# A change to a kernel

A Trainium2 kernel in raw Bass. Each change is traced through the code before it is run; then its result is given, and at the end why.

## The inputs

From the reference program:

~~~python
kernel_name = 'mk_decoder_preln_d1_seqx_r8_2ab280'
~~~

The reference program's inputs, by name, type and shape:

~~~text
x: float32 [8, 256, 128]
ctx_1024: float32 [8, 512, 128]
L0_attn_norm_scale: float32 [128]
L0_attn_wq: float32 [128, 16, 64]
L0_attn_wk: float32 [128, 16, 64]
L0_attn_wv: float32 [128, 16, 64]
L0_attn_w_out: float32 [16, 64, 128]
L0_attn_b_out: float32 [128]
L0_xattn_Wk: float32 [128, 128]
L0_xattn_Wv: float32 [128, 128]
L0_xattn_bv: float32 [128]
L0_xattn_Wq: float32 [128, 128]
L0_xattn_bq: float32 [128]
L0_xattn_Wo: float32 [128, 128]
L0_xattn_bo: float32 [128]
L0_ffn_w1: float32 [512, 128]
L0_ffn_b1: float32 [512]
L0_ffn_w2: float32 [128, 512]
L0_ffn_b2: float32 [128]
~~~

## The kernel

This version passes the check below. Parts that the changes do not touch are left out, as marked.

~~~python
from contextlib import ExitStack
import concourse.bass as bass
from concourse import mybir
F32 = mybir.dt.float32
F32R = mybir.dt.float32r
F16 = mybir.dt.float16
ALU = mybir.AluOpType
ACT = mybir.ActivationFunctionType
X_AXIS = mybir.AxisListType.X
P = 128
LN_EPS = 1e-5
RMS_EPS = 1e-6
QUANT_EPS = 1e-8
ROUND = 1.5 * 2.0**23
HALF_BASE = 1024.0
ROUND_HALF = ROUND + 0x6400
PLACE = {(0, 0): "W2", (0, 1): "TC", (1, 0): "W1", (2, 0): "W3", (2, 1): "TX", (3, 0): "QX", (3, 1): "TH",
         (4, 0): "SX0", (4, 1): "PX0", (5, 0): "SX1", (5, 1): "PX1", (6, 0): "UX", (6, 1): "OX", (7, 0): "V0"}
PAIRS_PER_BATCH = 8
PREPARE = ["TH", "V0"]
OWN = ["W1", "W2", "W3"]
AFTER_LAST = ["UX", "OX"]
LAST_PLACE = {k: t for k, t in PLACE.items() if t not in [*PREPARE, *AFTER_LAST]}
LAST_PLACE[7, 0] = "TL"
LAST_PLACE |= {(PAIRS_PER_BATCH, n): t for n, t in enumerate(AFTER_LAST)}
PLACES = {"first": {k: t for k, t in PLACE.items() if t in [*PREPARE, *OWN]}, "mid": PLACE, "last": LAST_PLACE}
PLACES["first"].pop((0, 0))
PLACES["first"] |= {(3, 0): "XW", (5, 0): "XE"}
TASKS = {kind: [places[k] for k in sorted(places)] for kind, places in PLACES.items()}
TASKS["start"] = [*PREPARE, "V2"]
PAIRED = ["TC", "TH", "TX", "QX", "TL", "XW"]
def decoder_layer(nc, x, ctx_in, norm_scale, wq, wk, wv, w_out, b_out, xWk, xWv, xbv, xWq, xbq,
                  xWo, xbo, w1, b1, w2, b2, out):
    B, S, D = x.shape
    H, E = wq.shape[1], wq.shape[2]
    SC = ctx_in.shape[1]
    F = w1.shape[0]
    QT = S // P
    CT = SC // P
    FT = F // P
    PAIRS = H // 2
    NT = B * QT
    assert D == P and 2 * E == P and PAIRS == PAIRS_PER_BATCH and QT == 2 and CT == 4 and B == 8 and FT == 4
    ASCALE = float(E) ** -0.5
    XSCALE = float(D) ** -0.5
    CHUNKS = NT // 4
    LAST = B - 1
    def before(kind, b, counted):
        per = {k: sum(t in counted for t in tasks) for k, tasks in TASKS.items()}
        if kind == "start":
            return 0
        if kind == "first":
            return per["start"]
        if kind == "mid":
            return b * per["mid"] + (per["start"] + per["first"] - per["mid"])
        before_last = per["start"] + per["first"] + (LAST - 1) * per["mid"]
        return before_last if kind == "last" else before_last + per["last"]
    def side_before(kind, b):
        return before(kind, b, [*PREPARE, *LAST_PLACE.values(), "XW", "XE", "V2"])
    def side_index(kind, b, task):
        return side_before(kind, b) + TASKS[kind].index(task)
    def pair_index(kind, b, task):
        return before(kind, b, PAIRED) + [t for t in TASKS[kind] if t in PAIRED].index(task)
    def wait(eng, sem, value):
        if isinstance(value, int) and value <= 0:
            return
        eng.wait_ge(sem, value)
    with ExitStack() as ctx:
        def sb(name, shape, dt=F32):
            return ctx.enter_context(nc.sbuf_tensor(name, shape, dt))
        def bank(name):
            return ctx.enter_context(nc.psum_tensor(name, [P, 512], F32))
        def sem(name):
            return ctx.enter_context(nc.semaphore(name))
# ... lines 75 to 121 left out
        pT = sb("pT", [P, 4, QT, S])
# ... lines 123 to 140 left out
        w1_sb = sb("w1_sb", [P, FT, D])
        w2_sb = sb("w2_sb", [P, F])
        b1_sb = sb("b1_sb", [P, FT])
        b2_sb = sb("b2_sb", [P, 1])
        w_abs = sb("w_abs", [P, FT + 1])
        w_s = sb("w_s", [P, FT + 1])
        w_inv = sb("w_inv", [P, FT + 1])
        w_t = sb("w_t", [P, 2 * F])
        w1_q = sb("w1_q", [P, FT, D], F16)
        w2_q = sb("w2_q", [P, FT, P], F16)
# ... lines 151 to 171 left out
        turned_bank = bank("turned_bank")
        q_banks = [bank("q_bank0"), bank("q_bank1")]
# ... lines 174 to 189 left out
        load_ffn = sem("load_ffn")
# ... lines 191 to 212 left out
        prob_done = sem("prob_done")
        pT_raw = sem("pT_raw")
        pT_done = sem("pT_done")
# ... lines 216 to 229 left out
        w_abs_done = sem("w_abs_done")
        w_s_done = sem("w_s_done")
        w_inv_done = sem("w_inv_done")
# ... lines 233 to 242 left out
        w_t_done = sem("w_t_done")
        w_q_done = sem("w_q_done")
# ... lines 245 to 280 left out
        def by_act(n, c):
            return c == FT - 1 or (c == FT - 2 and n % 2 == 1)
        def over_batches(eng, step):
            for j in range(PAIRS):
                step("first", 0, 0, -1, j)
            with eng.Fori(0, (B - 2) // 2) as i:
                for j in range(PAIRS):
                    step("mid", i * 2 + 1, 1, i, j)
                for j in range(PAIRS):
                    step("mid", i * 2 + 2, 0, i, j)
            for j in range(PAIRS):
                step("last", LAST, LAST % 2, (LAST - 1) // 2, j)
        def ahead(kind, j, pairs):
            return not (kind == "last" and j + pairs >= PAIRS)
        def side_at(kind, j, place):
            return PLACES[kind].get((j, place))
        block = ctx.enter_context(nc.Block())
        @block.sync
        def _(sp):
            def load_rows(b, parity):
                wait(sp, xn1_done, b - 1)
                wait(sp, xb_done, b - 1)
                sp.dma_start(x_sb[:, parity], x[bass.ds(b, 1)].rearrange("a (t p) d -> p (a t) d", p=P)
                             ).then_inc(load_x[parity], 16)
            def load_context(b, parity):
                wait(sp, ln_stats[2], b - 1)
                sp.dma_start(c_sb[:, parity], ctx_in[bass.ds(b, 1)].rearrange("a (t p) d -> p (a t) d", p=P)
                             ).then_inc(load_c[parity], 16)
            load_rows(0, 0)
            for half in range(2):
                cols = slice(half * 512, half * 512 + 512)
                sp.dma_start(wq_sb[:, cols], wq.rearrange("d h e -> d (h e)")[:, cols]).then_inc(load_wq[half], 16)
                sp.dma_start(wv_sb[:, cols], wv.rearrange("d h e -> d (h e)")[:, cols]).then_inc(load_wv[half], 16)
            load_rows(1, 1)
            sp.dma_start(wo_sb[:], w_out.rearrange("h e d -> (h e) d").rearrange("(j p) d -> p j d", p=P)
                          ).then_inc(load_wo, 16)
            for dst, src in ((xwq_sb, xWq), (xwk_sb, xWk), (xwv_sb, xWv), (xwo_sb, xWo)):
                sp.dma_start(dst[:], src).then_inc(load_cross, 16)
            for dst, src in ((xbq_sb, xbq), (xbv_sb, xbv)):
                sp.dma_start(dst[:], src.rearrange("(p a) -> p a", a=1)).then_inc(load_cross, 16)
            for dst, src in ((xbo_row, xbo), (bout_row, b_out)):
                sp.dma_start(dst[:], src.rearrange("(a d) -> a d", a=1).to_broadcast([P, D])).then_inc(load_cross, 16)
            load_context(0, 0)
            load_context(1, 1)
            sp.dma_start(w1_sb[:], w1.rearrange("(p c) d -> p c d", c=FT)).then_inc(load_ffn, 16)
            sp.dma_start(w2_sb[:], w2).then_inc(load_ffn, 16)
            sp.dma_start(b1_sb[:], b1.rearrange("(p c) -> p c", c=FT)).then_inc(load_ffn, 16)
            sp.dma_start(b2_sb[:], b2.rearrange("(p a) -> p a", a=1)).then_inc(load_ffn, 16)
            load_rows(2, 0)
            with sp.Fori(1, B // 2 - 1) as i:
                load_context(i * 2, 0)
                load_rows(i * 2 + 1, 1)
                load_context(i * 2 + 1, 1)
                load_rows(i * 2 + 2, 0)
            load_context(B - 2, 0)
            load_rows(B - 1, 1)
            load_context(B - 1, 1)
            out_v = out.rearrange("b (t p) d -> p (b t) d", p=P)
            for n in range(CHUNKS):
                sp.wait_ge(y_done, n + 1)
                sp.dma_start(out_v[:, 4 * n:4 * (n + 1), :], y_sb[:, n]).then_inc(stored, 16)
            sp.wait_ge(stored, 16 * CHUNKS)
        @block.tensor
        def _(pe):
            def three_passes(dst, lhs_hi, lhs_lo, rhs_hi, rhs_lo):
                nc.tensor.matmul(dst, lhs_hi, rhs_hi, start=True, stop=False)
                nc.tensor.matmul(dst, lhs_hi, rhs_lo, start=False, stop=False)
                return nc.tensor.matmul(dst, lhs_lo, rhs_hi, start=False, stop=True)
            def project_qk(pair, hp, bank):
                for n in range(2):
                    last = three_passes(bank[:, n * S:(n + 1) * S], wqk_hi[:, n, pair, :], wqk_lo[:, n, pair, :],
                                        ht_hi[:, hp], ht_lo[:, hp])
                last.then_inc(q_raw, 1)
            def scores(parity, banks=score_bank):
                for t in range(QT):
                    for n, (query, key) in enumerate(((q_hi, q_hi), (q_hi, q_lo), (q_lo, q_hi))):
                        for r in range(2):
                            rows = slice(r * E, (r + 1) * E)
                            last = nc.tensor.matmul(banks[r][:, t * S:(t + 1) * S],
                                                    query[rows, parity, 0, t * P:(t + 1) * P], key[rows, parity, 1, :],
                                                    start=(n == 0), stop=(n == 2))
                            if t == QT - 1 and n == 2:
                                last.then_inc(score_raw, 1)
            def turn_probs(slot):
                for kt in range(QT):
                    for t in range(QT):
                        last = nc.tensor.transpose(turned_bank[:, kt * S + t * P:kt * S + (t + 1) * P],
                                                   prob[:, slot, t, kt * P:(kt + 1) * P], ident[:])
                last.then_inc(pT_raw, 1)
            def values(pair, slots, vp):
                for kt in range(QT):
                    for r in range(2):
                        h = 2 * pair + r
                        last = nc.tensor.matmul(o_bank[r * E:(r + 1) * E, 0:S], v_sb[:, vp, kt, h * E:(h + 1) * E],
                                                pT[:, slots[r], kt, :], start=(kt == 0), stop=(kt == QT - 1))
                last.then_inc(o_raw, 1)
            def project_out(pair):
                for t in range(QT):
                    last = nc.tensor.matmul(acc_bank[:, t * D:(t + 1) * D], oT[:, pair % 2, t * P:(t + 1) * P],
                                            wo_sb[:, pair, :], start=(pair == 0 and t == 0),
                                            stop=(pair == PAIRS - 1), skip_group_check=True)
                if pair == PAIRS - 1:
                    last.then_inc(acc_raw, 1)
            def side(kind, b, p, i, task):
                wait(pe, side_free, side_index(kind, b, task))
                if task == "TH":
                    pe.wait_ge(xn1_done, b + 2)
                    for t in range(QT):
                        last = nc.tensor.transpose(side_bank[:, t * P:(t + 1) * P], xn1[:, t, :], ident[:])
                elif task == "XW":
                    pe.wait_ge(load_cross, 16 * 8)
                    nc.tensor.matmul(side_bank[:, 0:D], xwq_sb[:], xwk_sb[:], start=True, stop=True)
                    nc.tensor.matmul(side_bank[:, D:D + 1], xwk_sb[:], xbq_sb[:], start=True, stop=True)
                    last = nc.tensor.transpose(side_bank[:, 2 * D:3 * D], xwo_sb[:], ident[:])
                elif task == "XE":
                    pe.wait_ge(bv_wide_done, 1)
                    pe.wait_ge(xw_done, 2)
# ... lines 398 to 420 left out
                elif task[:2] == "PX":
                    for kt in range(CT):
                        last = nc.tensor.transpose(side_bank[:, kt * P:(kt + 1) * P],
                                                   x_prob[:, int(task[2]), kt * P:(kt + 1) * P], ident[:])
                elif task[:2] == "UX":
                    for kt in range(CT):
                        last = nc.tensor.matmul(side_bank[:, 0:S], c_sb[:, p, kt, :],
                                                x_pT[:, kt].rearrange("p t q -> p (t q)"),
                                                start=(kt == 0), stop=(kt == CT - 1))
                else:
                    for t in range(QT):
                        last = nc.tensor.matmul(side_bank[:, t * D:(t + 1) * D], uT[:, t * P:(t + 1) * P], e_sb[:],
                                                start=True, stop=True)
                last.then_inc(side_full, 1)
            def step(kind, b, parity, i, j):
                g = b * PAIRS + j
                more_q, more_scores, cross = ahead(kind, j, 3), ahead(kind, j, 2), kind != "first"
                if kind == "first" and j == 1:
                    pe.wait_ge(wqk_lo_done, 4)
                if more_q:
                    project_qk((j + 3) % PAIRS, parity if j < PAIRS - 3 else 1 - parity, q_banks[(j + 3) % 2])
                if task := side_at(kind, j, 0):
                    side(kind, b, 1 - parity, i, task)
                if cross and j == 1:
                    pe.wait_ge(o_done, g - 1)
                    project_out(PAIRS - 1)
                if more_scores:
                    pe.wait_ge(q_lo_done, g + 3)
                    pe.wait_ge(exp_done, 2 if kind == "first" and j == 0 else 2 * g + 4)
                    scores(j % 2)
                pe.wait_ge(prob_done, 2 * g + 1)
                wait(pe, pT_done, 2 * g)
                turn_probs(2 * j % 8)
                if not (kind == "first" and j < 1):
                    wait(pe, o_done, g - 1)
                if j != 1 and not (kind == "first" and j < 2):
                    if j == 2:
                        wait(pe, x1_done, b)
                    if kind == "first" and j == 2:
                        pe.wait_ge(load_wo, 16)
                    project_out((j - 2) % PAIRS)
                if task := side_at(kind, j, 1):
                    side(kind, b, 1 - parity, i, task)
                if not (kind == "first" and j < 1):
                    if j == 1:
                        pe.wait_ge(side_free, side_index(kind, b, "W1"))
                    slot = 2 * (j - 1) % 4
                    values((j - 1) % PAIRS, (slot, slot + 1), 1 - parity if j == 0 else parity)
                pe.wait_ge(prob_done, 2 * g + 2)
                pe.wait_ge(pT_done, 2 * g + 1)
                turn_probs(2 * j % 8 + 1)
            def keep_warm(count, lhs, rhs, dst):
                for _ in range(count):
                    nc.tensor.matmul(dst, lhs, rhs, start=True, stop=True)
            pe.wait_ge(consts, 1)
            keep_warm(12, ident[:], ident[:], score_bank[0][:, 0:P])
            side("start", -1, 0, 0, "TH")
            pe.wait_ge(side_free, 1)
            pe.wait_ge(wqk_lo_done, 2)
            project_qk(0, 0, q_banks[0])
            project_qk(1, 0, q_banks[1])
            project_qk(2, 0, turned_bank)
            side("start", -1, 0, 0, "V0")
            pe.wait_ge(q_lo_done, 1)
            scores(0)
            pe.wait_ge(q_lo_done, 2)
            scores(1, (o_bank, acc_bank))
            side("start", -1, 0, 0, "V2")
            over_batches(pe, step)
            pe.wait_ge(pT_done, B * H)
            pe.wait_ge(o_done, B * PAIRS - 1)
            values(PAIRS - 1, (2, 3), LAST % 2)
# ... lines 493 to 497 left out
            def turn_rows(dst, first, count):
                for t in range(count):
                    last = nc.tensor.transpose(dst[:, t * P:(t + 1) * P], xn3_all[:, first + t, :], ident[:])
                last.then_inc(xr_raw, 1)
# ... lines 502 to 512 left out
            for t in range(QT):
# ... lines 514 to 516 left out
                three_passes(score_bank[t][:], qx_hi[:, rows], qx_lo[:, rows], cT_hi[:], cT_lo[:]).then_inc(last_sx_raw, 1)
            pe.wait_ge(w_q_done, 2)
            for c in range(FT):
                nc.tensor.transpose(wq_bank[:, c * P:(c + 1) * P], w1_q[:, c, :], ident16[:])
# ... lines 521 to 540 left out
            def spread_max(n, dst):
                pe.wait_ge(fmax_done, n + 1)
                nc.tensor.matmul(dst, fmax[:, n:n + 1].to_broadcast([P, P]), ident[:], start=True, stop=True
                                 ).then_inc(gmax_raw, 1)
# ... lines 545 to 550 left out
            for n in range(CHUNKS):
                pe.wait_ge((xq_even, xq_odd)[n % 2], n // 2 + 1)
                for c in range(FT):
                    m = n * FT + c
                    if m == 2:
                        pe.wait_ge(xr_done, 5)
                    wait(pe, h_done, m - 3)
                    nc.tensor.matmul(h_banks[c][:], w1_qT[:, c, :], x_qT[:, n * 512:(n + 1) * 512],
                                     start=True, stop=True).then_inc(h_raw, 1)
                    if m >= 4:
                        keep_warm(1, w1_qT[:, c, :], x_qT[:, n * 512:(n + 1) * 512], side_bank[:])
# ... lines 562 to 565 left out
            def turn_back(n):
                pe.wait_ge(yT_done, n + 1)
                wait(pe, y_done, n - 1)
                for k in range(4):
                    last = nc.tensor.transpose(y_banks[n % 2][:, k * P:(k + 1) * P],
                                               xrT[:, (4 * n + k) * P:(4 * n + k + 1) * P], ident[:])
                last.then_inc(y_raw, 1)
            tiles_of = {True: 0, False: 0}
            for n in range(CHUNKS):
                wait(pe, yT_done, n - 1)
                for c in range(FT):
                    tiles_of[by_act(n, c)] += 1
                    pe.wait_ge(hq_act if by_act(n, c) else hq_dve, tiles_of[by_act(n, c)])
                    last = nc.tensor.matmul(yT_banks[n % 2][:], w2_qT[:, c, :], h_q[:, c, n * 512:(n + 1) * 512],
                                            start=(c == 0), stop=(c == FT - 1))
# ... lines 581 to 585 left out
        def _(act):
            def copy(dst, src, **kw):
                return nc.scalar.activation(dst, src, ACT.Copy, **kw)
            def split_hi(parity, bank):
                return copy(q_hi[:, parity].rearrange("p r q -> p (r q)"), bank[:]).then_inc(q_hi_done, 1)
            def exps(r, slot, banks=score_bank):
                for t in range(QT):
                    last = nc.scalar.activation(prob[:, slot, t, :], banks[r][:, t * S:(t + 1) * S], ACT.Exp,
                                                bias=negmax[:, slot, t:t + 1], scale=1.0,
                                                accum_out=rowsum[:, slot, t:t + 1])
                last.then_inc(exp_done, 1)
# ... lines 597 to 625 left out
            def step(kind, b, parity, i, j):
                g = b * PAIRS + j
                more_scores = ahead(kind, j, 2)
                if ahead(kind, j, 3):
                    act.wait_ge(q_raw, g + 4)
                    split_hi((j + 3) % 2, q_banks[(j + 3) % 2])
                if task := side_at(kind, j, 0):
                    side(kind, b, 1 - parity, task)
                if more_scores:
                    act.wait_ge(max_done, 2 * g + 5)
                    exps(0, (2 * j + 4) % 8)
                if task := side_at(kind, j, 1):
                    side(kind, b, 1 - parity, task)
                if more_scores:
                    act.wait_ge(max_done, 2 * g + 6)
                    exps(1, (2 * j + 5) % 8)
                if not (kind == "first" and j < 1):
                    act.wait_ge(o_raw, g)
                    copy(oT[:, (j - 1) % 2], o_bank[:, 0:S]).then_inc(o_done, 1)
                if kind == "last" and j == 1:
                    act.wait_ge(w_inv_done, 1)
                    for c in range(FT):
                        copy(w_t[:, c * D:(c + 1) * D], w1_sb[:, c, :], bias=ROUND, scale=w_inv[:, c:c + 1])
                    copy(w_t[:, F:2 * F], w2_sb[:], bias=ROUND, scale=w_inv[:, FT:FT + 1]).then_inc(w_t_done, 1)
            def load_keys(half):
                cols = slice(half * 512, half * 512 + 512)
                act.dma_start(wk_sb[:, cols], wk.rearrange("d h e -> d (h e)")[:, cols]).then_inc(load_wk[half], 16)
# ... lines 653 to 655 left out
            def weights_hi(n, half):
                copy(wqk_hi[:, n, 4 * half:4 * half + 4, :],
                     (wq_sb, wk_sb)[n][:, half * 512:half * 512 + 512].rearrange("p (j d) -> p j d", d=P),
                     scale=(ASCALE, 1.0)[n]).then_inc(wqk_hi_done, 1)
            def values_hi(half):
                cols = slice(half * 512, half * 512 + 512)
                act.wait_ge(load_wv[half], 16)
                copy(wv_hi[:, cols], wv_sb[:, cols]).then_inc(wv_hi_done, 1)
# ... lines 664 to 697 left out
            def keep_rows(src, first, count, value):
                act.wait_ge(xr_raw, value)
                nc.scalar.activation(xrT[:, first * P:(first + count) * P], src[:, 0:count * P], ACT.Relu
                                     ).then_inc(xr_done, 1)
# ... lines 702 to 739 left out
                act.wait_ge(yT_raw, n + 1)
                nc.scalar.activation(xrT[:, n * 512:(n + 1) * 512], yT_banks[n % 2][:], ACT.Identity,
                                     bias=b2_scaled[:], scale=s2_col[:]).then_inc(yT_done, 1)
        @block.vector
        def _(dve):
            def subtract(dst, whole, hi):
                return nc.vector.tensor_tensor(dst, whole, hi.bitcast(F32), ALU.subtract)
            def split_lo(parity, bank):
                subtract(q_lo[:, parity].rearrange("p r q -> p (r q)"), bank[:],
                         q_hi[:, parity].rearrange("p r q -> p (r q)")).then_inc(q_lo_done, 1)
            def maxima(r, slot, banks=score_bank):
                nc.vector.tensor_reduce(negmax[:, slot], banks[r][:].rearrange("p (t k) -> p t k", k=S), X_AXIS,
                                        ALU.max, negate=True).then_inc(max_done, 1)
            def invert_sums(slot):
                nc.vector.reciprocal(rinv[:, slot], rowsum[:, slot]).then_inc(rinv_done, 1)
            def keep_turned(slot):
                nc.vector.tensor_copy(pT[:, slot].rearrange("p k q -> p (k q)"), turned_bank[:]).then_inc(pT_done, 1)
            def statistics(k, src, n):
                for t in range(QT):
                    last = nc.vector.bn_stats(stats[k][:, t, :], src[t])
                last.then_inc(ln_stats[k], 1)
                dve.wait_ge(ln_stats[k], n)
            def aggregate(k, n, mul, add):
                for t in range(QT):
                    last = nc.vector.bn_aggr(mv[k][:, t, :], stats[k][:, t, :])
                last.then_inc(ln_mv[k], 1)
                dve.wait_ge(ln_mv[k], n)
                nc.vector.tensor_scalar(veps[k][:], mv[k][:, :, 1], mul, add, ALU.mult, ALU.add).then_inc(ln_veps[k], 1)
            FIRST_NORM = (1.0 + RMS_EPS, RMS_EPS * LN_EPS)
            PLAIN_NORM = (1.0, LN_EPS)
            def normalise(k, dst, src, n, done):
                dve.wait_ge(ln_rstd[k], n)
                for t in range(QT):
                    last = nc.vector.tensor_scalar(dst[t], src[t], mv[k][:, t, 0:1], rstd[k][:, t:t + 1],
                                                   ALU.subtract, ALU.mult)
                last.then_inc(done, 1)
            def tiles(t3):
                return [t3[:, t, :] for t in range(QT)]
            def batch_tiles(rows, b):
                return [rows[:, bass.ds((b - 1) * QT + t, 1), :].rearrange("p a d -> p (a d)") for t in range(QT)]
            def x2_of(b):
                return batch_tiles(x2_all, b)
            def residual(b, p):
                wait(dve, x1b_done, b - 1)
                dve.wait_ge(acc_raw, b)
                dve.wait_ge(xb_done, b)
                nc.vector.tensor_tensor(x1_sb[:], acc_bank[:, 0:S].rearrange("p (t d) -> p t d", d=D), xb_sb[:, p],
                                        ALU.add).then_inc(x1_done, 1)
                dve.wait_ge(x1_done, b)
                statistics(1, tiles(x1_sb), b)
            def side(kind, b, p, task):
                n = side_index(kind, b, task)
                if task in PAIRED:
# ... lines 793 to 796 left out
                    elif task == "XW":
                        nc.vector.scalar_tensor_tensor(out=c_lo[:], in0=side_bank[:, 0:D], scalar=XSCALE,
                                                       in1=c_hi[:].bitcast(F32), op0=ALU.mult, op1=ALU.subtract
                                                       ).then_inc(xw_done, 1)
                        nc.vector.tensor_scalar(qx_bias[:], side_bank[:, D:D + 1], XSCALE, None, ALU.mult).then_inc(xw_done, 1)
                        last = nc.vector.tensor_copy(xwoT[:], side_bank[:, 2 * D:3 * D])
                    elif task in ("TC", "TL"):
# ... lines 804 to 806 left out
                    else:
                        last = nc.vector.scalar_tensor_tensor(out=qx_lo[:], in0=side_bank[:, 0:S], scalar=qx_bias[:],
                                                              in1=qx_hi[:].bitcast(F32), op0=ALU.add, op1=ALU.subtract)
                    last.then_inc(side_free, 1)
                elif task == "XE":
                    dve.wait_ge(side_full, n + 1)
                    nc.vector.tensor_tensor(xout_row[:], side_bank[:, D:2 * D], xbo_row[:], ALU.add).then_inc(e_done, 1)
                    nc.vector.tensor_copy(e_sb[:], side_bank[:, 0:D]).then_inc(side_free, 1)
                elif task[:2] == "SX":
                    dve.wait_ge(side_full, n + 1)
                    t = int(task[2])
                    nc.vector.tensor_reduce(x_negmax[:, t:t + 1], side_bank[:], X_AXIS, ALU.max, negate=True
                                            ).then_inc(x_max_done, 1)
                elif task == "PX1":
                    dve.wait_ge(side_free, n)
                    nc.vector.reciprocal(x_rinv[:], x_rowsum[:]).then_inc(x_rinv_done, 1)
                elif task == "OX":
                    dve.wait_ge(side_full, n + 1)
                    dve.wait_ge(x_rinv_done, b)
                    dve.wait_ge(x1b_done, b)
                    x2 = x2_of(b)
                    for t in range(QT):
                        last = nc.vector.scalar_tensor_tensor(
                            out=x2[t], in0=side_bank[:, t * D:(t + 1) * D], scalar=x_rinv[:, t:t + 1],
                            in1=x1b_sb[:, t, :], op0=ALU.mult, op1=ALU.add)
                    last.then_inc(side_free, 1)
            def cross_norm(b):
                rows = xn3_all[:, bass.ds((b - 1) * QT, QT), :]
                normalise(2, batch_tiles(xn3_all, b), x2_of(b), b, xn3_done)
                dve.wait_ge(xn3_done, b)
                nc.vector.tensor_reduce(max3[:, bass.ds(b - 1, 1)], rows.rearrange("p t d -> p (t d)"), X_AXIS, ALU.max
                                        ).then_inc(max3_done, 1)
            def weights(j):
                if j == 0:
                    dve.wait_ge(load_ffn, 16 * 4)
                    nc.vector.tensor_reduce(w_abs[:, 0:FT], w1_sb[:], X_AXIS, ALU.max, apply_absolute_value=True
                                            ).then_inc(w_abs_done, 1)
                    nc.vector.tensor_reduce(w_abs[:, FT:FT + 1], w2_sb[:], X_AXIS, ALU.max, apply_absolute_value=True
                                            ).then_inc(w_abs_done, 1)
                    dve.wait_ge(w_abs_done, 2)
                    nc.vector.tensor_scalar(w_s[:], w_abs[:], QUANT_EPS, 1.0 / 127.0, ALU.max, ALU.mult).then_inc(w_s_done, 1)
                    dve.wait_ge(w_s_done, 1)
                    nc.vector.reciprocal(w_inv[:], w_s[:]).then_inc(w_inv_done, 1)
                elif j == 3:
                    dve.wait_ge(w_t_done, 1)
                    nc.vector.tensor_scalar(w1_q[:].rearrange("p c d -> p (c d)"), w_t[:, 0:F], ROUND, None, ALU.subtract
                                            ).then_inc(w_q_done, 1)
                    nc.vector.tensor_scalar(w2_q[:], w_t[:, F:2 * F].rearrange("p (f c) -> p c f", c=FT), ROUND, None,
                                            ALU.subtract).then_inc(w_q_done, 1)
            def step(kind, b, parity, i, j):
                g = b * PAIRS + j
                prepare, cross = kind != "last", kind != "first"
                more_scores = ahead(kind, j, 2)
                if ahead(kind, j, 1):
                    dve.wait_ge(exp_done, 2 * g + 4)
                    invert_sums((2 * j + 3) % 8)
                if kind == "mid" and j == PAIRS - 1:
                    aggregate(2, b, *PLAIN_NORM)
                if prepare and j == 0:
                    dve.wait_ge(load_x[1 - parity], (i + 2) * 16)
                    statistics(0, tiles(x_sb[:, 1 - parity]), b + 2)
                if cross and j == 2:
                    normalise(1, tiles(xn2), tiles(x1_sb), b, xn2_done)
                if prepare and j == 3:
                    normalise(0, tiles(xn1), tiles(x_sb[:, 1 - parity]), b + 2, xn1_done)
                if task := side_at(kind, j, 0):
                    side(kind, b, 1 - parity, task)
                if cross and j == 1:
                    residual(b, 1 - parity)
                if more_scores:
                    dve.wait_ge(score_raw, 2 * g + 5)
                    maxima(0, (2 * j + 4) % 8)
                dve.wait_ge(pT_raw, 2 * g + 1)
                keep_turned(2 * j % 4)
                if more_scores:
                    dve.wait_ge(score_raw, 2 * g + 6)
                    maxima(1, (2 * j + 5) % 8)
                if prepare and j == 0:
                    aggregate(0, b + 2, *FIRST_NORM)
                if cross and j == 1:
                    aggregate(1, b, *PLAIN_NORM)
                if ahead(kind, j, 3):
                    dve.wait_ge(q_hi_done, g + 4)
                    split_lo((j + 3) % 2, q_banks[(j + 3) % 2])
                if task := side_at(kind, j, 1):
                    side(kind, b, 1 - parity, task)
                if kind == "mid" and j == PAIRS - 2:
                    dve.wait_ge(side_free, side_index(kind, b, "OX") + 1)
                if more_scores:
                    dve.wait_ge(exp_done, 2 * g + 5)
                    invert_sums((2 * j + 4) % 8)
                dve.wait_ge(pT_raw, 2 * g + 2)
                keep_turned(2 * j % 4 + 1)
                if kind == "mid" and j == PAIRS - 2:
                    statistics(2, x2_of(b), b)
                if kind == "mid" and j == PAIRS - 1:
                    cross_norm(b)
                if kind == "last":
                    weights(j)
            dve.wait_ge(load_x[0], 16)
            statistics(0, tiles(x_sb[:, 0]), 1)
            aggregate(0, 1, *FIRST_NORM)
            def weights_lo(n, half, order):
                dve.wait_ge(wqk_hi_done, order)
                pairs = slice(4 * half, 4 * half + 4)
                nc.vector.scalar_tensor_tensor(
                    out=wqk_lo[:, n, pairs, :],
                    in0=(wq_sb, wk_sb)[n][:, half * 512:half * 512 + 512].rearrange("p (j d) -> p j d", d=P),
                    scalar=(ASCALE, 1.0)[n], in1=wqk_hi[:, n, pairs, :].bitcast(F32), op0=ALU.mult, op1=ALU.subtract
                ).then_inc(wqk_lo_done, 1)
            weights_lo(1, 0, 1)
            normalise(0, tiles(xn1), tiles(x_sb[:, 0]), 1, xn1_done)
            weights_lo(0, 0, 2)
            side("start", -1, 0, "TH")
            def values_lo(half):
                cols = slice(half * 512, half * 512 + 512)
                dve.wait_ge(wv_hi_done, half + 1)
                subtract(wv_lo[:, cols], wv_sb[:, cols], wv_hi[:, cols]).then_inc(wv_done, 1)
            values_lo(0)
            dve.wait_ge(q_hi_done, 1)
            split_lo(0, q_banks[0])
            dve.wait_ge(q_hi_done, 2)
            split_lo(1, q_banks[1])
            weights_lo(1, 1, 3)
            for h in range(2):
                dve.wait_ge(score_raw, h + 1)
                maxima(h, h)
            dve.wait_ge(q_hi_done, 3)
            split_lo(0, turned_bank)
            dve.wait_ge(score_raw, 3)
            maxima(0, 2, (o_bank, acc_bank))
            dve.wait_ge(exp_done, 1)
            invert_sums(0)
            dve.wait_ge(score_raw, 4)
            maxima(1, 3, (o_bank, acc_bank))
            dve.wait_ge(exp_done, 2)
            invert_sums(1)
            weights_lo(0, 1, 4)
            dve.wait_ge(exp_done, 3)
            invert_sums(2)
            values_lo(1)
            over_batches(dve, step)
            residual(B, LAST % 2)
            aggregate(1, B, *PLAIN_NORM)
            normalise(1, tiles(xn2), tiles(x1_sb), B, xn2_done)
            side("last", LAST, 1 - LAST % 2, "OX")
            dve.wait_ge(last_xT_hi, 1)
            subtract(x2T_lo[:], acc_bank[:, 0:S], x2T_hi[:]).then_inc(last_xT_lo, 1)
            dve.wait_ge(side_free, side_index("last", LAST, "OX") + 1)
            statistics(2, x2_of(LAST), LAST)
            aggregate(2, LAST, *PLAIN_NORM)
            dve.wait_ge(last_qx_hi, 1)
            nc.vector.scalar_tensor_tensor(out=qx_lo[:], in0=o_bank[:, 0:S], scalar=qx_bias[:], in1=qx_hi[:].bitcast(F32),
                                           op0=ALU.add, op1=ALU.subtract).then_inc(last_qx_lo, 1)
            cross_norm(LAST)
            for t in range(QT):
                dve.wait_ge(last_sx_raw, t + 1)
                nc.vector.tensor_reduce(x_negmax[:, t:t + 1], score_bank[t][:], X_AXIS, ALU.max, negate=True
                                        ).then_inc(x_max_done, 1)
            dve.wait_ge(last_px_raw, 1)
            nc.vector.tensor_copy(x_pT[:, :, 0, :], pT_bank[0][:].rearrange("p (k q) -> p k q", q=P)).then_inc(last_px_even, 1)
            dve.wait_ge(last_exp_done, 2)
            nc.vector.reciprocal(x_rinv[:], x_rowsum[:]).then_inc(x_rinv_done, 1)
            dve.wait_ge(w_q_done, 2)
            nc.vector.tensor_reduce(w_sum[:, 0:FT], w1_q[:], X_AXIS, ALU.add).then_inc(w_sum_done, 1)
            nc.vector.tensor_reduce(w_sum[:, FT:FT + 1], w2_q[:].rearrange("p c f -> p (c f)"), X_AXIS, ALU.add
                                    ).then_inc(w_sum_done, 1)
            dve.wait_ge(w_sum_done, 2)
            nc.vector.tensor_scalar(w_off[:], w_sum[:], HALF_BASE, None, ALU.mult).then_inc(w_off_done, 1)
            nc.vector.tensor_tensor(b_w[:, 0:FT], b1_sb[:], w_inv[:, 0:FT], ALU.mult).then_inc(w_off_done, 1)
            nc.vector.tensor_tensor(b_w[:, FT:FT + 1], b2_sb[:], w_inv[:, FT:FT + 1], ALU.mult).then_inc(w_off_done, 1)
            dve.wait_ge(x_rinv_done, B)
            dve.wait_ge(x1b_done, B)
            for t, bank_o in enumerate((o_bank, acc_bank)):
                dve.wait_ge(last_ox_raw, t + 1)
                nc.vector.scalar_tensor_tensor(out=x2_of(B)[t], in0=bank_o[:, 0:D], scalar=x_rinv[:, t:t + 1],
                                               in1=x1b_sb[:, t, :], op0=ALU.mult, op1=ALU.add).then_inc(last_x2_done, 1)
            dve.wait_ge(last_x2_done, 2)
            statistics(2, x2_of(B), B)
            aggregate(2, B, *PLAIN_NORM)
            nc.vector.tensor_reduce(x2_top[:], x2_all[:, NT - QT:NT, :], X_AXIS, ALU.max).then_inc(x2_top_done, 1)
            dve.wait_ge(ln_rstd[2], B)
            dve.wait_ge(x2_top_done, 1)
            for t in range(QT):
                nc.vector.tensor_scalar(max3[:, LAST + t:LAST + t + 1], x2_top[:, t:t + 1], mv[2][:, t, 0:1],
                                        rstd[2][:, t:t + 1], ALU.subtract, ALU.mult).then_inc(max3_done, 1)
            def spread(n):
                dve.wait_ge(gmax_raw, n + 1)
                nc.vector.tensor_reduce(gmax[:, n:n + 1], acc_bank[:, (n + 1) * P:(n + 2) * P], X_AXIS, ALU.max
                                        ).then_inc(gmax_done, 1)
                dve.wait_ge(gmax_done, n + 1)
                nc.vector.tensor_scalar(s_act[:, n:n + 1], gmax[:, n:n + 1], QUANT_EPS, 1.0 / 255.0, ALU.max, ALU.mult
                                        ).then_inc(s_act_done, 1)
                dve.wait_ge(s_act_done, n + 1)
                nc.vector.reciprocal(s_inv[:, n:n + 1], s_act[:, n:n + 1]).then_inc(s_inv_done, 1)
                dve.wait_ge(s_inv_done, n + 1)
            def bias_columns(n, cols, done):
                nc.vector.tensor_scalar(b_t[:, cols], b_w[:, cols], s_inv[:, n:n + 1], ROUND, ALU.mult, ALU.add
                                        ).then_inc(b_t_done, 1)
                dve.wait_ge(b_t_done, n + 1)
                nc.vector.scalar_tensor_tensor(out=b_col[:, cols], in0=b_t[:, cols], scalar=ROUND, in1=w_off[:, cols],
                                               op0=ALU.subtract, op1=ALU.subtract).then_inc(done, 1)
            dve.wait_ge(max3_done, LAST + QT)
            nc.vector.tensor_reduce(fmax[:, 0:1], max3[:], X_AXIS, ALU.max).then_inc(fmax_done, 1)
            normalise(2, batch_tiles(xn3_all, B), x2_of(B), B, xn3_done)
            spread(0)
            dve.wait_ge(xr_done, 3)
            def quantise_x(n):
                nc.vector.tensor_scalar(xrT[:, n * 512:(n + 1) * 512], xrT[:, n * 512:(n + 1) * 512], s_inv[:, 0:1],
                                        ROUND_HALF, ALU.mult, ALU.add).then_inc((xq_even, xq_odd)[n % 2], 1)
            quantise_x(0)
            dve.wait_ge(w_off_done, 3)
# ... lines 1019 to 1022 left out
            quantise_x(3)
            nc.vector.tensor_scalar(s1_col[:], w_s[:, 0:FT], s_act[:, 0:1], None, ALU.mult).then_inc(s1_done, 1)
            for n in range(CHUNKS):
                for c in range(FT):
# ... lines 1027 to 1036 left out
            spread(1)
            nc.vector.tensor_scalar(h_scale[:], s1_col[:], s_inv[:, 1:2], None, ALU.mult).then_inc(h_scale_done, 1)
            nc.vector.tensor_scalar(s2_col[:], w_s[:, FT:FT + 1], s_act[:, 1:2], None, ALU.mult).then_inc(s2_done, 1)
            dve.wait_ge(h_scale_done, 1)
            for n in range(CHUNKS):
# ... lines 1042 to 1046 left out
                if n == 0:
                    bias_columns(1, slice(FT, FT + 1), b2_raw)
                    dve.wait_ge(s2_done, 1)
                    dve.wait_ge(b2_raw, 1)
                    nc.vector.tensor_tensor(b2_scaled[:], b_col[:, FT:FT + 1], s2_col[:], ALU.mult).then_inc(b2_done, 1)
            for n in range(CHUNKS):
                dve.wait_ge(y_raw, n + 1)
# ... lines 1054 to 1056 left out
        def _(pool):
            def inverse_root(k, n):
                pool.wait_ge(ln_veps[k], n)
                nc.gpsimd.tensor_tensor(rstd[k][:], veps[k][:], ln_pow[:], ALU.pow).then_inc(ln_rstd[k], 1)
            def add_bias(p):
                nc.gpsimd.tensor_tensor(xb_sb[:, p], x_sb[:, p], bout_row[:].unsqueeze(1).to_broadcast([P, QT, D]),
                                        ALU.add).then_inc(xb_done, 1)
            def scale_probs(slot):
                nc.gpsimd.tensor_tensor(prob[:, slot], prob[:, slot], rinv[:, slot].unsqueeze(2).to_broadcast([P, QT, S]),
                                        ALU.mult).then_inc(prob_done, 1)
            def cross_bias(b):
                pool.wait_ge(e_done, 1)
                pool.wait_ge(x1_done, b)
                wait(pool, ln_stats[2], b - 1)
                nc.gpsimd.tensor_tensor(x1b_sb[:], x1_sb[:], xout_row[:].unsqueeze(1).to_broadcast([P, QT, D]),
                                        ALU.add).then_inc(x1b_done, 1)
            def step(kind, b, parity, i, j):
                g = b * PAIRS + j
                prepare, cross = kind != "last", kind != "first"
                more_scores = ahead(kind, j, 2)
                if prepare and j == 0:
                    inverse_root(0, b + 2)
                if kind == "mid" and j == PAIRS - 1:
                    inverse_root(2, b)
                if cross and j == 1:
                    inverse_root(1, b)
                if more_scores:
                    pool.wait_ge(rinv_done, 2 * g + 5)
                    scale_probs((2 * j + 4) % 8)
                if prepare and j == 2:
                    wait(pool, x1_done, b)
                    add_bias(1 - parity)
                if cross and j == 3:
                    cross_bias(b)
                if more_scores:
                    pool.wait_ge(rinv_done, 2 * g + 6)
                    scale_probs((2 * j + 5) % 8)
            nc.gpsimd.memset(ident[:], 0.0).then_inc(consts_zero, 1)
            nc.gpsimd.memset(ln_pow[:], -0.5).then_inc(consts_zero, 1)
            pool.wait_ge(consts_zero, 2)
            nc.gpsimd.affine_select(out=ident[:], in_=ident[:], compare_op=ALU.not_equal, fill=1.0, base=0,
                                    pattern=[[-1, P]], channel_multiplier=1).then_inc(consts, 1)
            inverse_root(0, 1)
            pool.wait_ge(consts, 1)
            nc.gpsimd.tensor_copy(ident16[:], ident[:]).then_inc(consts, 1)
            for h in range(4):
                pool.wait_ge(rinv_done, h + 1)
                scale_probs(h)
            pool.wait_ge(load_cross, 16 * 8)
            nc.gpsimd.tensor_copy(xbv_wide[:], xbv_sb[:].to_broadcast([P, P])).then_inc(bv_wide_done, 1)
            pool.wait_ge(load_x[0], 16)
            add_bias(0)
            over_batches(pool, step)
            inverse_root(1, B)
            inverse_root(2, LAST)
            cross_bias(B)
            inverse_root(2, B)
_INS = ['x', 'ctx_1024', 'L0_attn_norm_scale', 'L0_attn_wq', 'L0_attn_wk', 'L0_attn_wv', 'L0_attn_w_out',
        'L0_attn_b_out', 'L0_xattn_Wk', 'L0_xattn_Wv', 'L0_xattn_bv', 'L0_xattn_Wq', 'L0_xattn_bq', 'L0_xattn_Wo',
        'L0_xattn_bo', 'L0_ffn_w1', 'L0_ffn_b1', 'L0_ffn_w2', 'L0_ffn_b2']
def kernel(**inputs):
# ... lines 1118 to 1123 left out
    for name in _INS:
        a = _np.ascontiguousarray(inputs[name])
        arrays[f"in_{name}_dram"] = a
        args.append(nc.dram_tensor(f"in_{name}_dram", a.shape, _mybir.dt.from_np(a.dtype), kind="ExternalInput").ap())
    out = nc.dram_tensor("out_0_dram", inputs["x"].shape, _mybir.dt.float32, kind="ExternalOutput").ap()
# ... lines 1129 to 1132 left out
~~~

## The check

Each version is built for the chip and then run in the instruction-level simulator with its race detector on. The run must end, and the outputs must be finite and agree with the reference within bounds. A version can fail by a data race, a semaphore race, a deadlock, NaN or inf, wrong values, a read of memory that it has not written, or a refusal by the build. The simulator fills memory that was never written with NaN and refuses most reads of bytes that still belong to an earlier tile.

## Change 1, to the kernel above

~~~diff
--- before.py
+++ after.py
@@ -21,7 +21,7 @@
 OWN = ["W1", "W2", "W3"]
 AFTER_LAST = ["UX", "OX"]
 LAST_PLACE = {k: t for k, t in PLACE.items() if t not in [*PREPARE, *AFTER_LAST]}
-LAST_PLACE[7, 0] = "TL"
+LAST_PLACE[6, 1] = "TL"
 LAST_PLACE |= {(PAIRS_PER_BATCH, n): t for n, t in enumerate(AFTER_LAST)}
 PLACES = {"first": {k: t for k, t in PLACE.items() if t in [*PREPARE, *OWN]}, "mid": PLACE, "last": LAST_PLACE}
 PLACES["first"].pop((0, 0))
@@ -294,6 +294,14 @@
             return not (kind == "last" and j + pairs >= PAIRS)
         def side_at(kind, j, place):
             return PLACES[kind].get((j, place))
+        def late(kind, j):
+            return kind == "last" and j >= PAIRS - 3
+        def turned_in(kind, j, r):
+            if late(kind, j):
+                return (turned_bank, *q_banks)[(2 * (j - PAIRS + 3) + r) % 3]
+            return turned_bank
+        def copied_before(kind, g, j, r):
+            return 2 * g + r - (2 if late(kind, j) and (j > PAIRS - 3 or r) else 0)
         block = ctx.enter_context(nc.Block())
         @block.sync
         def _(sp):
@@ -361,10 +369,10 @@
                                                     start=(n == 0), stop=(n == 2))
                             if t == QT - 1 and n == 2:
                                 last.then_inc(score_raw, 1)
-            def turn_probs(slot):
+            def turn_probs(slot, bank):
                 for kt in range(QT):
                     for t in range(QT):
-                        last = nc.tensor.transpose(turned_bank[:, kt * S + t * P:kt * S + (t + 1) * P],
+                        last = nc.tensor.transpose(bank[:, kt * S + t * P:kt * S + (t + 1) * P],
                                                    prob[:, slot, t, kt * P:(kt + 1) * P], ident[:])
                 last.then_inc(pT_raw, 1)
             def values(pair, slots, vp):
@@ -449,8 +457,13 @@
                     pe.wait_ge(exp_done, 2 if kind == "first" and j == 0 else 2 * g + 4)
                     scores(j % 2)
                 pe.wait_ge(prob_done, 2 * g + 1)
-                wait(pe, pT_done, 2 * g)
-                turn_probs(2 * j % 8)
+                wait(pe, pT_done, copied_before(kind, g, j, 0))
+                turn_probs(2 * j % 8, turned_in(kind, j, 0))
+                no_scores = kind == "last" and j >= PAIRS - 2
+                if no_scores:
+                    pe.wait_ge(prob_done, 2 * g + 2)
+                    pe.wait_ge(pT_done, copied_before(kind, g, j, 1))
+                    turn_probs(2 * j % 8 + 1, turned_in(kind, j, 1))
                 if not (kind == "first" and j < 1):
                     wait(pe, o_done, g - 1)
                 if j != 1 and not (kind == "first" and j < 2):
@@ -466,9 +479,10 @@
                         pe.wait_ge(side_free, side_index(kind, b, "W1"))
                     slot = 2 * (j - 1) % 4
                     values((j - 1) % PAIRS, (slot, slot + 1), 1 - parity if j == 0 else parity)
-                pe.wait_ge(prob_done, 2 * g + 2)
-                pe.wait_ge(pT_done, 2 * g + 1)
-                turn_probs(2 * j % 8 + 1)
+                if not no_scores:
+                    pe.wait_ge(prob_done, 2 * g + 2)
+                    pe.wait_ge(pT_done, copied_before(kind, g, j, 1))
+                    turn_probs(2 * j % 8 + 1, turned_in(kind, j, 1))
             def keep_warm(count, lhs, rhs, dst):
                 for _ in range(count):
                     nc.tensor.matmul(dst, lhs, rhs, start=True, stop=True)
@@ -752,8 +766,8 @@
                                         ALU.max, negate=True).then_inc(max_done, 1)
             def invert_sums(slot):
                 nc.vector.reciprocal(rinv[:, slot], rowsum[:, slot]).then_inc(rinv_done, 1)
-            def keep_turned(slot):
-                nc.vector.tensor_copy(pT[:, slot].rearrange("p k q -> p (k q)"), turned_bank[:]).then_inc(pT_done, 1)
+            def keep_turned(slot, bank):
+                nc.vector.tensor_copy(pT[:, slot].rearrange("p k q -> p (k q)"), bank[:]).then_inc(pT_done, 1)
             def statistics(k, src, n):
                 for t in range(QT):
                     last = nc.vector.bn_stats(stats[k][:, t, :], src[t])
@@ -836,23 +850,22 @@
                 dve.wait_ge(xn3_done, b)
                 nc.vector.tensor_reduce(max3[:, bass.ds(b - 1, 1)], rows.rearrange("p t d -> p (t d)"), X_AXIS, ALU.max
                                         ).then_inc(max3_done, 1)
-            def weights(j):
-                if j == 0:
-                    dve.wait_ge(load_ffn, 16 * 4)
-                    nc.vector.tensor_reduce(w_abs[:, 0:FT], w1_sb[:], X_AXIS, ALU.max, apply_absolute_value=True
-                                            ).then_inc(w_abs_done, 1)
-                    nc.vector.tensor_reduce(w_abs[:, FT:FT + 1], w2_sb[:], X_AXIS, ALU.max, apply_absolute_value=True
-                                            ).then_inc(w_abs_done, 1)
-                    dve.wait_ge(w_abs_done, 2)
-                    nc.vector.tensor_scalar(w_s[:], w_abs[:], QUANT_EPS, 1.0 / 127.0, ALU.max, ALU.mult).then_inc(w_s_done, 1)
-                    dve.wait_ge(w_s_done, 1)
-                    nc.vector.reciprocal(w_inv[:], w_s[:]).then_inc(w_inv_done, 1)
-                elif j == 3:
-                    dve.wait_ge(w_t_done, 1)
-                    nc.vector.tensor_scalar(w1_q[:].rearrange("p c d -> p (c d)"), w_t[:, 0:F], ROUND, None, ALU.subtract
-                                            ).then_inc(w_q_done, 1)
-                    nc.vector.tensor_scalar(w2_q[:], w_t[:, F:2 * F].rearrange("p (f c) -> p c f", c=FT), ROUND, None,
-                                            ALU.subtract).then_inc(w_q_done, 1)
+            def weight_scales():
+                dve.wait_ge(load_ffn, 16 * 4)
+                nc.vector.tensor_reduce(w_abs[:, 0:FT], w1_sb[:], X_AXIS, ALU.max, apply_absolute_value=True
+                                        ).then_inc(w_abs_done, 1)
+                nc.vector.tensor_reduce(w_abs[:, FT:FT + 1], w2_sb[:], X_AXIS, ALU.max, apply_absolute_value=True
+                                        ).then_inc(w_abs_done, 1)
+                dve.wait_ge(w_abs_done, 2)
+                nc.vector.tensor_scalar(w_s[:], w_abs[:], QUANT_EPS, 1.0 / 127.0, ALU.max, ALU.mult).then_inc(w_s_done, 1)
+                dve.wait_ge(w_s_done, 1)
+                nc.vector.reciprocal(w_inv[:], w_s[:]).then_inc(w_inv_done, 1)
+            def round_weights():
+                dve.wait_ge(w_t_done, 1)
+                nc.vector.tensor_scalar(w1_q[:].rearrange("p c d -> p (c d)"), w_t[:, 0:F], ROUND, None, ALU.subtract
+                                        ).then_inc(w_q_done, 1)
+                nc.vector.tensor_scalar(w2_q[:], w_t[:, F:2 * F].rearrange("p (f c) -> p c f", c=FT), ROUND, None,
+                                        ALU.subtract).then_inc(w_q_done, 1)
             def step(kind, b, parity, i, j):
                 g = b * PAIRS + j
                 prepare, cross = kind != "last", kind != "first"
@@ -877,7 +890,11 @@
                     dve.wait_ge(score_raw, 2 * g + 5)
                     maxima(0, (2 * j + 4) % 8)
                 dve.wait_ge(pT_raw, 2 * g + 1)
-                keep_turned(2 * j % 4)
+                keep_turned(2 * j % 4, turned_in(kind, j, 0))
+                no_scores = kind == "last" and j >= PAIRS - 2
+                if no_scores:
+                    dve.wait_ge(pT_raw, 2 * g + 2)
+                    keep_turned(2 * j % 4 + 1, turned_in(kind, j, 1))
                 if more_scores:
                     dve.wait_ge(score_raw, 2 * g + 6)
                     maxima(1, (2 * j + 5) % 8)
@@ -895,14 +912,15 @@
                 if more_scores:
                     dve.wait_ge(exp_done, 2 * g + 5)
                     invert_sums((2 * j + 4) % 8)
-                dve.wait_ge(pT_raw, 2 * g + 2)
-                keep_turned(2 * j % 4 + 1)
+                if not no_scores:
+                    dve.wait_ge(pT_raw, 2 * g + 2)
+                    keep_turned(2 * j % 4 + 1, turned_in(kind, j, 1))
                 if kind == "mid" and j == PAIRS - 2:
                     statistics(2, x2_of(b), b)
                 if kind == "mid" and j == PAIRS - 1:
                     cross_norm(b)
-                if kind == "last":
-                    weights(j)
+                if kind == "last" and j == 0:
+                    weight_scales()
             dve.wait_ge(load_x[0], 16)
             statistics(0, tiles(x_sb[:, 0]), 1)
             aggregate(0, 1, *FIRST_NORM)
@@ -946,6 +964,7 @@
             invert_sums(2)
             values_lo(1)
             over_batches(dve, step)
+            round_weights()
             residual(B, LAST % 2)
             aggregate(1, B, *PLAIN_NORM)
             normalise(1, tiles(xn2), tiles(x1_sb), B, xn2_done)
~~~

### Trace

1. The hunks in order.
   - `LAST_PLACE[6, 1] = "TL"`: the last batch's TL task moves from step 7 place 0 to step 6 place 1 (`side_bank`, `side_free`, `side_full`).
   - `late`, `turned_in`, `copied_before`: choose a PSUM bank among `turned_bank`, `q_banks[0]`, `q_banks[1]`, and a `pT_done` threshold.
   - PE `turn_probs(slot, bank)`: the destination bank becomes a parameter.
   - PE `step`: new `pT_done` thresholds; for last j=6,7 the second turn moves before `project_out` and `values`.
   - DVE `keep_turned(slot, bank)`: the source bank becomes a parameter.
   - `weights(j)` is split into `weight_scales` and `round_weights`; the waits travel with their blocks.
   - DVE `step`: the second copy of j=6,7 moves up; `weight_scales()` stays at last j=0.
   - `round_weights()` runs after `over_batches` (`w_t`, `w1_q`, `w2_q`, `w_q_done`).

2. TL order. The last batch's sorted keys are W2, TC, W1, W3, TX, QX, SX0, PX0, SX1, PX1, then (6,1) TL, (8,0) UX, (8,1) OX. The old order also had TL between PX1 and UX. `side_index` and `pair_index` give unchanged numbers, and all three engines use the same `PLACES`. The TL bodies are partly left out. PE still waits `side_free` for all earlier tasks, so `side_bank` is handed over through `wait(pe, side_free, side_index(kind, b, task))`.

3. Bank rotation. With index `(2 * (j - PAIRS + 3) + r) % 3`: j=5 gives turned, q0; j=6 gives q1, turned; j=7 gives q0, q1. In the last batch b=7, g = 61, 62, 63 for j = 5, 6, 7. Copy number 2g+r+1 belongs to turn r of g.

4. Are the q banks free of projections? `ahead("last", j, 3)` stops at j=4, which projects pair 7 into `q_banks[1]`; pair 6 went to `q_banks[0]` at j=3. At j=5 `more_scores` still holds (5+2 < 8), and PE executes `pe.wait_ge(q_lo_done, g + 3)` = 64. That is all 64 pairs, and each `split_lo` itself waits for `q_hi_done`. Both readers of both banks are therefore finished before j=5's r=1 turn writes q0. Free.

5. Bank reuse under the new thresholds.
   - j=5 r=0: waits 122, every earlier copy from turned.
   - j=5 r=1: waits 123-2 = 121; q0 is free by step 4.
   - j=6 r=0: waits 122; q1 is free by step 4.
   - j=6 r=1: into turned, waits 125-2 = 123, which is the copy of j=5 r=0. Correct.
   - j=7 r=0: into q0, waits 124, the copy of j=5 r=1. Correct.
   - j=7 r=1: into q1, waits 127-2 = 125, the copy of j=6 r=0. Correct.
   As bank protection the numbers are exact.

6. Did the old threshold protect anything else? `values((j - 1) % PAIRS, ...)` in step j reads `pT[:, slots[r], kt, :]` for the previous pair, both slots. The previous code waited `pT_done` 2g at the head of the step, meaning both copies of pair j-1 had landed. In `values` itself there is no wait. So the old bank wait was also the read-after-write wait for `pT`.

7. Step j=6 (g=62). `values(5, (2, 3), ...)` needs copies 123 (slot 2) and 124 (slot 3). PE has waited `pT_done` for 122 and then 123. Copy 124 is not covered by these. The other waits are `prob_done` 126, `o_done` 61, and TL's waits, which include left-out lines. `prob_done` 126 comes from Pool after `rinv_done` 126, which DVE increments at the head of its step 5, before the copy into slot 3 at that step's end. `o_done` 61 comes from ACT after `o_raw`, a PE product. None of these printed waits reaches copy 124.

8. Step j=7 (g=63) is printed whole, and `side_at("last", 7, ...)` is empty at both places. `values(6, (0, 1), ...)` needs copies 125 (slot 0) and 126 (slot 1). The PE waits before it are:
   - `prob_done` 127 and 128;
   - `pT_done` 124, then 125;
   - `o_done` 62.
   Copy 126 is DVE's `keep_turned(1, turned_bank)` in step 6, after `dve.wait_ge(pT_raw, 126)`. `prob_done` 128 rests on `rinv_done` 128, raised by `invert_sums((2 * j + 3) % 8)` at the head of DVE's step 6, before copy 126.

9. Could `o_done` 62 carry the order indirectly? ACT raises it in its step 6 after `act.wait_ge(o_raw, 62)`, that is PE's `values(5)` in step 6, and after ACT's TL part. PE's TL waits only for earlier tasks' `side_free`, plus unseen lines. DVE's own TL part follows copy 126, but its `side_free` is next needed by UX, after the loop. The left-out ACT TL branch might conceivably wait on DVE, though its printed place is the hi half, on which DVE's lo half depends. On the printed lines nothing orders copy 126 before `values(6)`.

10. Does program order help? Copy 126 is on DVE and the read is on PE. The Trainium skill's overview says that engines run in parallel with their own instruction streams and synchronise only through semaphores. So the write of `pT[:, 1]` by DVE and the read by PE are concurrent accesses to the same SBUF bytes, with only copy 125 awaited. The same holds for slot 3 in step 7 of this trace.

11. The reverse hazard on `pT`. DVE's copy at step j overwrites slots read by `values(j-2)`, issued in PE step j-1. The copy waits for `pT_raw` of a turn in PE step j, later than that. The TensorE page of the Trainium skill says matmuls complete in program order, so that pair is ordered, the moved r=1 turn included.

12. The remaining places. After the loop, `pe.wait_ge(pT_done, B * H)` = 128 covers `values(PAIRS - 1, (2, 3), ...)` and frees both q banks for the tail. `weight_scales` at last j=0 still feeds ACT's `act.wait_ge(w_inv_done, 1)` at j=1. `round_weights` waits `w_t_done` 1, long raised, and its two increments precede both printed waits for `w_q_done` 2. No cycle appears: each late turn waits for a copy whose own turn was issued earlier. Operands remain legal, because DVE reads PSUM fp32 and PE writes full 512-column fp32 banks.

13. Weighing. The bank rotation, TL's order and the weight split hold. The lowered `pT_done` thresholds drop the wait that made the second half of the preceding pair's `pT` visible to `values` at j=6 and j=7. At j=7 the printed lines show it nearly complete; at j=6 left-out TL lines intervene. Stale finite probabilities could also give wrong numbers, but the unordered pair exists on any schedule and the race detector should meet it first. The forecast is a data race on `pT` between the DVE copy and the PE read.

Verdict before the run: it fails with a data race (chance of passing: 5 in 100).

### Result

The version failed with a data race.

~~~text
RaceCondition: Single-core race (core 0)
READ(pT) without proper synchronization with prior op WRITE(pT) which is DVE instruction #680, but this READ is only synchronized with DVE instructions through #677.
Prior Instruction I-3766 : DVE TensorCopy wait:S[pT_raw]>=124 out=[dt.float32@pT_set+1536:[[2048, 128], [1, 512]]] in=[dt.float32@q_bank0_set:[[512, 128], [1, 512]]]  update:S[pT_done]++1
Current Instruction I-1840 :  PE Matmult out=[dt.float32@o_bank_set+32768:[[512, 64], [1, 256]]] in=[dt.float32@pT_set+1536:[[2048, 128], [1, 256]], dt.float32@v_sb_set+2752:[[4096, 128], [1, 64]]] start_tensor_calc=True stop_tensor_calc=False tile_size=(128, 64) tile_position=(0, 64) 
~~~

## Trying a fix

Step 7 found it. The write is copy 124, from `q_bank0` into `pT` slot 3 at offset 1536; the read, with `v_sb` offset 2752 (head 11), is `values(5)` at j=6. `values` needs its own `pT_done` wait, as in step 8's j=7.

~~~diff
--- before.py
+++ after.py
@@ -478,4 +478,6 @@
                     if j == 1:
                         pe.wait_ge(side_free, side_index(kind, b, "W1"))
+                    if no_scores:
+                        pe.wait_ge(pT_done, 2 * g)
                     slot = 2 * (j - 1) % 4
                     values((j - 1) % PAIRS, (slot, slot + 1), 1 - parity if j == 0 else parity)
~~~

The new wait asks for 124 at j=6 and 126 at j=7, both copies of the preceding pair, while the turns keep their lowered bank thresholds and their early place. At j=5 the wait for 122 already covers `values(4)`. Each awaited copy depends on a turn issued in the previous PE step, so no cycle appears. The remaining risk is a second fault in the moved TL task, whose bodies are partly left out, or in the tail; that risk looks small. Chance of passing: 88 in 100.

The patched version passed the check.

The run bears out the cause and forecast: with waits for 124 and 126 before `values`, no race is reported, and the moved TL task and tail raise no second fault; nothing was run on a chip. The patch cures the fault. It gives up only the overlap of `values(5)` and `values(6)` with the preceding pair's second copy, which was never legal. The j=7 wait was not tested alone.

## Why change 1 failed

The Trainium skill's overview gives the deciding rule: engines run in parallel and only semaphores order them, so a chip could also read stale `pT` (not run). Before the change, PE's `wait(pe, pT_done, 2 * g)` ahead of the first `turn_probs` of each step guarded `turned_bank` and, by the same value, made both copies of the preceding pair visible to `values`.

The trace in hindsight. The forecast before the first run was right, and so was its cause. Step 7 decided it: "Copy 124 is not covered by these". Two wordings are loose. Step 6 puts the old wait at the head of the step, while it stands before the first `turn_probs`, after `project_qk` and `scores`. Step 5 calls the bank numbers exact, while 121 at j=5 r=1 and 122 at j=6 r=0 are more than q0 and q1 need, since no earlier copy reads those banks.

Step 7 left the TL waits open because their lines are left out; the message settles that they do not order copy 124. Step 9's doubt about ACT's TL branch at j=7 is not settled, as the failing run stopped at the earlier read. Its remark that the branch's "printed place is the hi half" has no printed line behind it, since ACT's `side` is left out. The second place, copy 126 in step 8, is covered in the patched version by the wait for 126.

To carry over. When a wait's threshold is lowered, here because buffers now rotate over more banks, list every later read or write that the old value also ordered, here `values` reading `pT`, and check that a wait or a chain of waits still orders each.
